# Parallel transformer block: layer norm, grouped-query attention, gated feed-forward network

A Trainium2 kernel in raw Bass for eight cores, and a series of changes to it. Each change is traced through the code, then its result is given.

A prologue normalises sixteen row tiles, transposes them on TensorE into `xn`, and projects keys, values and queries, staging the results to DRAM scratch. The feed-forward part then runs 96 units for each of two row halves; each unit forms a 2×2 block product from seven products, whose weight sums sit in two alternating buffers `wab`, built either by accumulating DMAs or by VectorE. Attention and the feed-forward units are Python generators, and the output projection `project` follows each of the last eight down units. Each engine has its own instruction list, and order between engines comes only from tokens: every `op` adds 1 to its engine's semaphore, every `dma` adds 16 to a lane, and `wait` records the count that is needed.

## The inputs

The reference program's inputs, by name, type and shape, before any split over the cores:

~~~text
L0_attn_x: float32 [8, 2048, 2048]
L0_attn_W_q: float32 [2048, 2048]
L0_attn_W_k: float32 [2048, 512]
L0_attn_W_v: float32 [2048, 512]
L0_attn_W_o: float32 [2048, 2048]
L0_ffn_w_gate: int8 [2048, 8192]
L0_ffn_w_up: int8 [2048, 8192]
L0_ffn_w_down: int8 [8192, 2048]
L0_ffn_s_gate: float32 [8192]
L0_ffn_s_up: float32 [8192]
L0_ffn_s_down: float32 [2048]
~~~

## The kernel

This version passes the check below. Parts that the changes do not touch are left out, as marked.

~~~python
import contextlib
import math
import numpy as np
import concourse.bass as bass
import concourse.mybir as mybir
from concourse.bass_utils import run_bass_kernel_spmd
F32 = mybir.dt.float32
BF16 = mybir.dt.bfloat16
I8 = mybir.dt.int8
AF = mybir.ActivationFunctionType
ALU = mybir.AluOpType
AX = mybir.AxisListType
S = 2048
D = 2048
H = 16
G = 4
DC = 16
HB = 8
NT = 4
TS = 512
IC = 64
NP = 2
RING = 7
WO_RING = 6
CH = 4
UNITS = 96
LEAD = 80
LAST = 87 * 56 - 28
STEPS = 260
NEG_CBOUND = -1.02 / (2.0 * math.sqrt(128.0))
INV_SQRT_HD = 1.0 / math.sqrt(128.0)
W11, W22, WS2, WS5, WS6, WS7, WS1 = range(7)
X11, X22, XP1, XM3, XM4, XP6, XP7 = range(7)
class Sem:
    def __init__(self, h):
        self.h = h
        self.n = 0
def build_program():
    nc = bass.Bass("TRN2", target_bir_lowering=False)
    dt = nc.dram_tensor
    x_nat = dt("x_nat", [S, D], F32, kind="ExternalInput").ap()
    xTd = dt("xT", [D, S], F32, kind="ExternalInput").ap()
    wqd = dt("wq", [H, 128, DC, 128], F32, kind="ExternalInput").ap()
    wkd = dt("wk", [G, 128, DC, 128], F32, kind="ExternalInput").ap()
    wvd = dt("wv", [128, DC, 512], F32, kind="ExternalInput").ap()
    wod = dt("wo", [DC, 128, DC, 128], F32, kind="ExternalInput").ap()
    wgd = dt("wg8", [IC // 2, 128, 6, HB, 128], I8, kind="ExternalInput").ap()
    wud = dt("wu8", [IC // 2, 128, 6, HB, 128], I8, kind="ExternalInput").ap()
    wdd = dt("wd8", [CH * HB, 128, 6, HB, 128], I8, kind="ExternalInput").ap()
    sgd = dt("sg", [128, IC], F32, kind="ExternalInput").ap()
# ... lines 51 to 63 left out
    def wait(eng, *tokens):
        for tok in tokens:
            if tok is None:
                continue
            sem, val = tok
            if val > 0 and waited[eng].get(id(sem), 0) < val:
                waited[eng][id(sem)] = val
                streams[eng].append(lambda e, h=sem.h, v=val: e.wait_ge(h, v))
    stack = contextlib.ExitStack()
    with stack:
        mksem = lambda name: Sem(stack.enter_context(nc.semaphore(name)))
        done_by = {"t": mksem("s_t"), "v": mksem("s_v"), "s": mksem("s_s"), "g": mksem("s_g")}
        def op(eng, build):
            sem = done_by[eng]
            sem.n += 1
            streams[eng].append(lambda e, b=build, h=sem.h: b(e).then_inc(h, 1))
            return (sem, sem.n)
        def dma(eng, lane, build):
            lane.n += 16
            streams[eng].append(lambda e, b=build, h=lane.h: b(e).then_inc(h, 16))
            return (lane, lane.n)
        def mm(out, lhsT, rhs, start, stop):
            streams["t"].append(lambda t, o=out, l=lhsT, r=rhs, a=start, z=stop: t.matmul(
                o, l, r, start=a, stop=z, skip_group_check=True))
        def mm_last(out, lhsT, rhs, start, stop):
            return op("t", lambda t, o=out, l=lhsT, r=rhs, a=start, z=stop: t.matmul(
                o, l, r, start=a, stop=z, skip_group_check=True))
        top = [nc.sbuf_base + 31 & ~31]
        def place(name, shape, dtype, offset=None):
            size = 4 if dtype == F32 else 2
            for n in shape[1:]:
                size *= n
            if offset is None:
                offset = top[0]
                top[0] += size + 31 & ~31
            return nc.alloc_sbuf_tensor_at(name, shape, dtype, offset=offset)
        def region(size):
            at = top[0]
            top[0] += size
            return at
        KB = 1024
# ... lines 105 to 114 left out
        a_kv = region(16 * KB)
        a_et = region(16 * KB)
        a_sm = region(14 * KB)
        a_ring = region(28 * KB)
# ... lines 119 to 125 left out
        cos_sb = [place("cos_sb%d" % i, [128, TS], F32, a_kv + 4 * KB * i) for i in range(NT)]
        sin_sb = [place("sin_sb%d" % i, [128, TS], F32, a_kv + 4 * KB * i + 2 * KB) for i in range(NT)]
        rpa = [place("rpa%d" % i, [128, TS], F32, a_sm + 4 * KB * i) for i in range(2)]
        rpb = [place("rpb%d" % i, [128, TS], F32, a_sm + 4 * KB * i + 2 * KB) for i in range(2)]
        sqb = [place("sqb%d" % i, [128, TS], BF16, a_sm + 8 * KB + KB * i) for i in range(2)]
        kst = [place("kst%d" % i, [128, TS], BF16, a_sm + 10 * KB + KB * i) for i in range(2)]
        vst = [place("vst%d" % i, [128, TS], BF16, a_et + KB * i) for i in range(2)]
        at = [a_et + 2 * KB]
        def small(name, shape, dtype=F32):
            size = 4 if dtype == F32 else 2
            for n in shape[1:]:
                size *= n
            at[0] += size + 31 & ~31
            assert at[0] <= a_et + 16 * KB
            return place(name, shape, dtype, at[0] - (size + 31 & ~31))
        ident = small("ident_sb", [128, 128], BF16)
        sg_sb = small("sg_sb", [128, IC])
# ... lines 143 to 168 left out
        att = [[place("att0", [128, HB, TS], BF16, a_kv), place("att0b", [128, HB, TS], BF16, a_kv + 8 * KB)],
               [place("att1", [128, HB, TS], BF16, a_et), place("att1b", [128, HB, TS], BF16, a_sm)]]
        wo_sb = [place("wo_sb%d" % i, [128, DC, 128], BF16, a_r[0] + 8 * KB * (XP6, XP7, XP1)[i // 2] + 4 * KB * (i % 2))
                 for i in range(WO_RING)]
        ps_s = stack.enter_context(nc.psum_tensor("ps_s", [128, 2, 512], F32))
        ps_av = stack.enter_context(nc.psum_tensor("ps_av", [128, 512], F32))
        ps_m = stack.enter_context(nc.psum_tensor("ps_m", [128, 512], F32))
        lanes = lambda name, n: [mksem("l_%s%d" % (name, i)) for i in range(n)]
        l_ring = lanes("ring", RING)
        l_w = [lanes("wa", 3), lanes("wb", 3)]
        l_x = lanes("x", 4)
        l_const = mksem("l_const")
        l_id = mksem("l_id")
        l_wv = mksem("l_wv")
        l_cs = lanes("cs", NT)
        l_kst = lanes("kst", 2)
        l_vst = lanes("vst", 2)
        l_spill = lanes("spill", 2)
        l_xop = lanes("xop", 7)
        l_kv = lanes("kv", 2)
        l_qr = lanes("qr", 2)
        l_ao = lanes("ao", 2)
        l_att = lanes("att", 2)
        l_wo = lanes("wo", WO_RING)
        l_init = mksem("l_init")
        l_final = mksem("l_final")
        l_out = lanes("out", 3)
        class Blocks:
            def __init__(self, sources, first, gates):
                self.sources, self.first, self.gates = sources, first, gates
                self.loaded, self.used = [], []
            def request(self, n):
                while len(self.loaded) <= min(n, len(self.sources) - 1):
                    k = len(self.loaded)
                    i = (self.first + k) % RING
                    wait("g", *([self.used[k - RING]] if k >= RING else self.gates[i]))
                    self.loaded.append(dma("g", l_ring[i], lambda g, d=ring[i], s=self.sources[k]: g.dma_start(
                        d[:], s)))
            def take(self, n):
                wait("t", self.loaded[n])
                return ring[(self.first + n) % RING]
            def release(self, n, done):
                assert n == len(self.used)
                self.used.append(done)
                self.request(n + RING)
        units = []
        for c in range(CH):
            for i in range(c * HB, c * HB + HB):
                units += [("gate", i)] * (i == 0 or i % HB > 0) + [("up", i)]
            units += [("gate", c * HB + HB)] * (c + 1 < CH) + [("down", c * HB + j) for j in range(HB)]
        assert len(units) == UNITS == 96
        quarters = {"gate": wgd, "up": wud, "down": wdd}
        w_free = [[None] * 4, [None] * 4]
        w_ready = [[None] * 5, [None] * 5]
        PLAIN, CROSS, SUM67, DIFF, SUM5 = range(5)
        units *= NP
        def set_of(u):
            return u % 2
        def on_vector(u):
            kinds = [kind for kind, i in units[max(u - 2, 0):u + 1]]
            return u == 1 or "down" in kinds[:-1] or kinds[-2:] == ["up", "down"]
        def load_operands(u, k):
            s, (kind, i) = set_of(u), units[u]
            first = 2 if k == CROSS else 0
            src = quarters[kind][i][:, first:first + 2]
            wait("g", w_free[s][k])
            w_ready[s][k] = dma("g", l_w[s][k], lambda g: g.dma_start(wab[s][:, 2 * k:2 * k + 2], src))
        def add_operands(u, k):
            s, (kind, i) = set_of(u), units[u]
            first = 4 if k == CROSS else 2
            src = quarters[kind][i][:, first:first + 2]
            wait("g", w_ready[s][k])
            w_ready[s][k] = dma("g", l_w[s][k], lambda g: g.dma_start(
                wab[s][:, 2 * k:2 * k + 2], src, accum_op=ALU.add))
            if k == CROSS:
                w_ready[s][SUM5] = w_ready[s][CROSS]
        def sum_operands(u, k):
            s = set_of(u)
            w = wab[s]
            wait("v", w_ready[s][PLAIN])
            if k == DIFF:
                wait("v", w_free[s][DIFF])
                build = lambda v: v.tensor_sub(w[:, WS1], w[:, W11], w[:, W22])
            if k == SUM67:
                wait("v", w_ready[s][CROSS], w_free[s][SUM67])
                build = lambda v: v.tensor_add(w[:, WS6:WS7 + 1], w[:, W11:W22 + 1], w[:, WS2:WS5 + 1])
            if k == CROSS:
                wait("v", w_ready[s][SUM67])
                build = lambda v: v.tensor_add(w[:, WS2], w[:, WS2], w[:, W22])
            if k == SUM5:
                build = lambda v: v.tensor_add(w[:, WS5], w[:, WS5], w[:, W11])
            w_ready[s][k] = op("v", build)
        op("g", lambda g: g.memset(ones[:], 1.0))
        op("g", lambda g: g.memset(eps_sb[:], 1e-5))
        consts = op("g", lambda g: g.memset(isq_sb[:], INV_SQRT_HD))
        id_loaded = dma("g", l_id, lambda g: g.dma_start(ident[:], idd))
        wait("s", consts)
        op("s", lambda s: s.activation(spare[:, 0:1], isq_sb[:], AF.Sqrt, bias=eps_sb[:]))
        wait("t", consts, id_loaded)
        x_free = [None] * 4
        x_loaded = [None] * 16
        def load_x(i):
            wait("y", x_free[i % 4])
            x_loaded[i] = dma("y", l_x[i % 4], lambda y, b=i % 4, r=i * 128: y.dma_start(
                x_t[b][:], x_nat[r:r + 128, :]))
        for i in range(4):
            load_x(i)
        cs_loaded = [None] * NT
        def load_cs(t):
            dma("y", l_cs[t], lambda y: y.dma_start(cos_sb[t][:], cosd[:, t * TS:t * TS + TS]))
            cs_loaded[t] = dma("y", l_cs[t], lambda y: y.dma_start(sin_sb[t][:], sind[:, t * TS:t * TS + TS]))
        proj = Blocks([wkd[g] for g in range(G)] + [wqd[h] for h in range(H)], 1, [[]] * RING)
        wait("g", x_loaded[1])
        proj.request(0)
        wait("g", x_loaded[3])
        proj.request(3)
        st6_free = [None] * 2
# ... lines 286 to 290 left out
        t_turn = [0]
        def ln_stats(i):
            p, q = i // 2 % 2, i % 2
            wait("v", x_loaded[i], st6_free[q], nmr_free[p])
            for c in range(4):
                last = op("v", lambda v, b=i % 4, cc=c, qq=i % 2: v.bn_stats(
                    st6[qq][:, cc, :], x_t[b][:, cc * 512:cc * 512 + 512]))
            wait("v", last)
            st6_free[q] = op("v", lambda v, pp=p, qq=q: v.bn_aggr(mv[pp][:, qq, :], st6[qq][:]))
            return st6_free[q]
        def ln_scale(p, lo_, n, stats):
            wait("s", stats)
            root = op("s", lambda s: s.activation(
                std[p][:, lo_:lo_ + n], mv[p][:, lo_:lo_ + n, 1], AF.Sqrt, bias=eps_sb[:]))
            wait("v", root)
            r = op("v", lambda v: v.reciprocal(rstd[p][:, lo_:lo_ + n], std[p][:, lo_:lo_ + n]))
            wait("v", r)
            for k in range(lo_, lo_ + n):
                last = op("v", lambda v, kk=k: v.tensor_scalar(
                    nmr[p][:, kk:kk + 1], mv[p][:, kk, 0:1], rstd[p][:, kk:kk + 1], -1.0,
                    ALU.mult, ALU.mult))
            nmr_free[p] = last
            return last
        def ln_apply(i, scale_ready):
            p, q = i // 2 % 2, i % 2
            wait("s", scale_ready, x_loaded[i], rows_free[i % 4])
            rows_ready[i] = op("s", lambda s: s.activation(
                xn_tm[i % 4][:], x_t[i % 4][:], AF.Identity,
                bias=nmr[p][:, q:q + 1], scale=rstd[p][:, q:q + 1]))
            x_free[i % 4] = rows_ready[i]
        def ln_transpose(i, halves):
            t, sub = i // 4, i % 4
            wait("t", rows_ready[i])
            for half in range(2):
                b = t_turn[0] % 2
                t_turn[0] += 1
                wait("t", t_free[b])
                for k in range(8):
                    done = op("t", lambda t_, bb=b, kk=k, d=half * 8 + k, q=i % 4: t_.transpose(
                        ps_t[bb][:, kk, :], xn_tm[q][:, d * 128:d * 128 + 128], ident[:]))
                eng = halves[half]
                wait(eng, done)
                dst = xn[t][:, half * 8:half * 8 + 8, sub * 128:sub * 128 + 128]
                if eng == "v":
                    t_free[b] = op("v", lambda v, d=dst, bb=b: v.tensor_copy(d, ps_t[bb][:]))
                else:
                    t_free[b] = op("s", lambda s, d=dst, bb=b: s.activation(d, ps_t[bb][:], AF.Copy))
                cols_ready[i][half] = t_free[b]
            rows_free[i % 4] = done
            if i % 4 == 3 and t >= NP:
                for a in range(4):
                    wait("y", *cols_ready[4 * t + a])
                spilled[t - NP] = dma("y", l_spill[t - NP], lambda y: y.dma_start(xscr[t - NP], xn[t][:]))
        spilled = [None, None]
        m_free = [None]
        av_free = [None]
        s_free = [None, None]
        with contextlib.ExitStack() as pro:
            ps_t = [pro.enter_context(nc.psum_tensor("ps_t%d" % i, [128, 8, 128], BF16)) for i in range(2)]
            ps_k = [pro.enter_context(nc.psum_tensor("ps_k%d" % i, [128, 512], F32)) for i in range(2)]
            banks = [ps_k[0], ps_k[1], ps_av]
            bank_free = [(), (), ()]
            b_turn = [0]
            rp_free = [None, None]
            sq_free = [None, None]
            st_free = [None, None]
            vs_free = [None, None]
            behind = []
            def norms(left):
                while len(behind) > left:
                    squared, k, dst = behind.pop(0)
                    wait("t", squared, m_free[0])
                    summed = mm_last(ps_m[:], ones[:], sqb[k][:], True, True)
                    sq_free[k] = summed
                    wait("v", summed)
                    m_free[0] = op("v", lambda v, d=dst: v.reduce_max(d, ps_m[:], axis=AX.X))
            def rotated(n, t, dst, biggest, between=()):
                w = proj.take(n)
                b, r = b_turn[0] % 3, b_turn[0] % 2
                b_turn[0] += 1
                bank = banks[b]
                wait("t", *bank_free[b])
                for a in range(4 * t, 4 * t + 4):
                    wait("t", *cols_ready[a])
                for d in range(DC - 1):
                    mm(bank[:], w[:, d, :], xn[t][:, d, :], d == 0, False)
                done = mm_last(bank[:], w[:, DC - 1, :], xn[t][:, DC - 1, :], False, True)
                norms(1)
                for f in between:
                    f()
                wait("v", done, cs_loaded[t], rp_free[r])
                op("v", lambda v: v.tensor_mul(rpa[r][:], bank[:], cos_sb[t][:]))
                op("v", lambda v: v.tensor_mul(rpb[r][0:64, :], bank[64:128, :], sin_sb[t][0:64, :]))
                freed = op("v", lambda v: v.tensor_mul(rpb[r][64:128, :], bank[0:64, :], sin_sb[t][64:128, :]))
                wait("s", freed, sq_free[r])
                squared = op("s", lambda s: s.activation(sqb[r][:], bank[:], AF.Square))
                behind.append((squared, r, biggest))
                bank_free[b] = (squared,)
                wait("g", freed, st_free[r])
                rp_free[r] = op("g", lambda g: g.tensor_add(kst[r][:], rpa[r][:], rpb[r][:]))
                wait("y", rp_free[r])
                st_free[r] = dma("y", l_kst[r], lambda y: y.dma_start(dst, kst[r][:]))
                return done
            def v_rows(t, sub, between=()):
                vb, tc = sub % 2, 4 * t + sub
                wait("t", wv_loaded, s_free[vb])
                for d in range(DC - 1):
                    mm(ps_s[:, vb, :], xn[t][:, d, sub * 128:sub * 128 + 128], wv_sb[:, d, :], d == 0, False)
                done = mm_last(ps_s[:, vb, :], xn[t][:, DC - 1, sub * 128:sub * 128 + 128],
                               wv_sb[:, DC - 1, :], False, True)
                norms(1)
                for f in between:
                    f()
                wait("s", done, vs_free[vb])
                s_free[vb] = op("s", lambda s: s.activation(vst[vb][:], ps_s[:, vb, :], AF.Copy))
                wait("y", s_free[vb])
                vs_free[vb] = dma("y", l_vst[vb], lambda y: y.dma_start(
                    vscr[:, :, tc, :], vst[vb][:].rearrange("p (g d) -> p g d", g=G)))
                return done
            def keys(t, g, between=()):
                done = rotated(g, t, kscr[g][:, t * TS:t * TS + TS], kmaxs[:, g, t:t + 1], between)
                if t == NT - 1:
                    proj.release(g, done)
                return done
            def ln_stage(t, j):
                i = 4 * t
                if j in (0, 1, 2, 3):
                    if j == 2:
                        ln_apply(i + 1, pair_scale[0])
                        load_next(i + 1)
                    ln_stats(i + j)
                    if j % 2:
                        pair_scale[0] = ln_scale((i + j) // 2 % 2, 0, 2, st6_free[1])
                        ln_apply(i + j - 1, pair_scale[0])
                        load_next(i + j - 1)
                if j == 4:
                    ln_apply(i + 3, pair_scale[0])
                    load_next(i + 3)
                if j >= 4:
                    ln_transpose(i + j - 4, ("s", "s"))
            def load_next(i):
                if i + 4 < 16:
                    load_x(i + 4)
            pair_scale = [None]
            stage = lambda t, j: (lambda: ln_stage(t, j))
            for i in range(4):
                stats = ln_stats(i)
                ln_apply(i, ln_scale(i // 2 % 2, i % 2, 1, stats))
                load_x(i + 4)
                if i == 0:
                    load_cs(0)
                if i:
                    ln_transpose(i - 1, ("s", "s") if i < 3 else ("v", "v"))
            ln_transpose(3, ("s", "v"))
            load_cs(1)
            ln_stage(1, 0)
            ln_stage(1, 1)
            keys(0, 0, [stage(1, 2), stage(1, 3)])
            wait("g", x_loaded[7])
            wv_loaded = dma("g", l_wv, lambda g: g.dma_start(wv_sb[:], wvd))
            keys(0, 1, [stage(1, 4)])
            keys(0, 2, [stage(1, 5)])
            ln_stage(1, 6)
            keys(0, 3, [stage(1, 7)])
            for dst, src in ((sg_sb, sgd), (su_sb, sud), (sd_sb, sdd)):
                scales = dma("y", l_const, lambda y, d=dst, s=src: y.dma_start(d[:], s))
            groups = [(keys, 1, k) for k in range(4)] + [(v_rows, t, k) for t in (0, 1) for k in range(4)]
            groups += [(what, t, k) for t in (2, 3) for what in (keys, v_rows) for k in range(4)]
            for n, (what, t, k) in enumerate(groups):
                v_last = what(t, k, [stage(2 + n // 8, n % 8)] if n < 16 else ())
                if n == 4:
                    load_cs(2)
                    load_cs(3)
                if n == 11:
                    wait("g", x_loaded[15])
                    proj.request(RING - 1)
            wait("v", scales)
            op("v", lambda v: v.tensor_scalar_mul(sgh[:], sg_sb[:], 0.5))
            wait("v", (done_by["v"], done_by["v"].n))
            scale_tables = op("v", lambda v: v.tensor_mul(sgu[:], sgh[:], su_sb[:]))
            wait("v", scale_tables)
            wait("s", scales)
            pair_rows = (rows_ready[15], rows_free[3], v_last)
            wait("s", *pair_rows)
            wait("v", *pair_rows)
            X = xop
            xop_ready = []
            sums = [(XP1, xn[0], 0, xn[1], HB, ALU.add), (XM3, xn[1], 0, xn[1], HB, ALU.subtract),
                    (XM4, xn[0], HB, xn[0], 0, ALU.subtract), (XP6, xn[0], 0, xn[1], 0, ALU.add),
                    (XP7, xn[0], HB, xn[1], HB, ALU.add)]
            for h in range(H):
# ... lines 482 to 484 left out
                if h == 0:
                    xop_ready.append(op("s", lambda s: s.activation(X[:, X11], xn[0][:, 0:HB, :], AF.Copy)))
                    xop_ready.append(op("s", lambda s: s.activation(X[:, X22], xn[1][:, HB:DC, :], AF.Copy)))
                if h % 2 and sums:
                    slot, one, d1, two, d2, how = sums.pop(0)
                    xop_ready.append(op("v", lambda v, s=slot, a=one, i=d1, b=two, k=d2, f=how: v.tensor_tensor(
                        X[:, s], a[:, i:i + HB, :], b[:, k:k + HB, :], f)))
                if h == 10:
                    op("s", lambda s: s.activation(spare[:, 1:2], isq_sb[:], AF.Exp))
                if h == 10:
                    w_free[0][:2] = proj.used[13:15]
                    load_operands(0, PLAIN)
                    load_operands(0, CROSS)
                if h == 11:
                    w_free[0][SUM67] = proj.used[15]
                    load_operands(0, SUM67)
                    add_operands(0, CROSS)
                if h == 12:
                    w_free[0][DIFF] = proj.used[16]
                    sum_operands(0, DIFF)
                    add_operands(0, SUM67)
                if h == 14:
                    w_free[1][:2] = proj.used[17:19]
                    load_operands(1, PLAIN)
                    load_operands(1, CROSS)
                init = dma("y", l_init, lambda y, d=h * 128: y.dma_start(outd[d:d + 128, :], xTd[d:d + 128, :]))
            w_free[1][2:] = [proj.used[19]] * 2
            pro_free = [[t_free[0]], [t_free[1]], list(bank_free[0]), list(bank_free[1])]
            av_free[0] = bank_free[2][0]
            def finish_norms():
                norms(0)
                wait("v", m_free[0])
                kmax_ready = op("v", lambda v: v.reduce_max(kmax[:], kmaxs[:], axis=AX.X))
                wait("v", kmax_ready)
                for g in range(G):
                    bias_ready = op("v", lambda v, g=g: v.tensor_scalar(
                        bias[:, g], qmaxs[:, g], kmax[:, g:g + 1], NEG_CBOUND, ALU.add, ALU.mult))
                wait("s", bias_ready)
                wait("g", bias_ready)
        ps_f = [stack.enter_context(nc.psum_tensor("ps_f%d" % i, [128, 512], F32)) for i in range(4)]
# ... lines 525 to 528 left out
        def take_ost():
            b = ost_turn[0] % 3
            ost_turn[0] += 1
            return b
        def add_to_output(p, dc, b, cols, written):
            wait("g", written, out_last.get((p, dc), init))
            t0 = 2 * p * TS
            out_last[p, dc] = ost_free[b] = dma("g", l_out[b], lambda g: g.dma_start(
                outd[dc * 128:dc * 128 + 128, t0 + cols.start * TS:t0 + cols.stop * TS].rearrange(
                    "q (t s) -> q t s", s=TS), ost[b][:, cols], accum_op=ALU.add))
# ... lines 539 to 542 left out
        x_read = [None]
        wo_banks = [(ps_s[:, 0, :], []), (ps_s[:, 1, :], []), (ps_av[:], []), (ps_m[:], [])]
        wo_done = [None]
        def ffn(p, x_ready, att_ready, hooks):
# ... lines 547 to 554 left out
            wo_gates = [None] * 3
            def request_wo(n):
                i = n % WO_RING
                wait("g", wo_used[n - WO_RING] if n >= WO_RING else wo_gates[i // 2])
                wo_loaded.append(dma("g", l_wo[i], lambda g, f=wod[n ^ 1]: g.dma_start(wo_sb[i][:], f)))
            def project(j):
                if (p, j) == (NP - 1, HB - 1):
                    wait("y", (done_by["v"], done_by["v"].n), out_last[p, DC - 2])
                    final_loaded = dma("y", l_final, lambda y: y.dma_start(
                        final[:], outd[(DC - 2) * 128:(DC - 1) * 128, S // 2:].rearrange("q (t s) -> q t s", s=TS)))
                if j == 0:
                    request_wo(2)
                    request_wo(3)
                for n in (2 * j, 2 * j + 1):
                    dc = n ^ 1
                    b = staged.pop(dc)
                    plain = (p, n) == (NP - 1, DC - 1)
                    if plain:
                        wait("v", ost_written[dc, 0], ost_written[dc, 1], final_loaded)
                        ost_written[dc, 0] = ost_written[dc, 1] = op("v", lambda v: v.tensor_add(
                            ost[b][:], ost[b][:], final[:]))
                    w = wo_sb[n % WO_RING]
                    for tile in range(2):
                        bank, free = wo_banks[(2 * n + tile) % 4]
                        wait("t", wo_loaded[n], *free, *att_ready[tile])
                        for k in range(DC):
                            how = (bank, w[:, k, :], att[tile][k // HB][:, k % HB, :], k == 0, k == DC - 1)
                            if k < DC - 1:
                                mm(*how)
                                yield
                        done = mm_last(*how)
                        while later:
# ... lines 587 to 591 left out
                        if plain:
                            wait("y", added)
                            dma("y", l_final, lambda y, b=b, t=tile: y.dma_start(
                                outd[dc * 128:dc * 128 + 128, (2 * p + t) * TS:(2 * p + t + 1) * TS], ost[b][:, t]))
                        if n == DC - 1 and tile == 0:
                            kv_free[:] = [[done], [done]]
                        if tile == 0:
                            yield
                    wo_used.append(done)
                    if n + 4 < DC:
                        request_wo(n + 4)
                    if not plain:
                        add_to_output(p, dc, b, slice(0, 2), added)
                    if n in hooks:
                        hooks[n](done)
                    yield
                wo_done[0] = done
            def product(u, slot, piece, x, bank, start, stop, needs):
                w = wab[set_of(u)]
                X = fop if units[u][0] == "down" else xop
                wait("t", w_ready[set_of(u)][piece], *needs, *([fop_ready[x]] if X is fop else x_ready[x]))
                for d in range(HB - 1):
                    mm(ps_f[bank][:], w[:, slot, d, :], X[:, x, d, :], start and d == 0, False)
                    yield
                done = mm_last(ps_f[bank][:], w[:, slot, HB - 1, :], X[:, x, HB - 1, :], False, stop)
                due, later[:] = later[:], []
                for f in due:
                    f()
                return done
            def on_u(build):
                wait("v", u_last[0])
                u_last[0] = op("v", build)
                return u_last[0]
            def gate_result(ic, k, src, ready, freed):
                def squash():
                    wait("s", ready, th_free[k])
                    tanh = op("s", lambda s: s.activation(
                        th[k][:], src[:], AF.Tanh, scale=sgh[:, ic:ic + 1]))
                    def close():
                        wait("v", ready, tanh)
                        th_ready[k] = op("v", lambda v: v.scalar_tensor_tensor(
                            th[k][:], th[k][:], 1.0, src[:], ALU.add, ALU.mult))
                        freed(th_ready[k])
                    later.append(close)
# ... lines 636 to 647 left out
                def combine(dst, one, two, how):
                    wait("v", fop_ready[one], fop_ready[two])
                    fop_ready[dst] = op("v", lambda v: v.tensor_tensor(
                        fop[:, dst, i, :], fop[:, one, i, :], fop[:, two, i, :], how))
# ... lines 652 to 661 left out
                def scale():
                    b = staged[dc] = staged[dc] if dc in staged else take_ost()
                    wait("s", ready, ost_free[b])
                    written = op("s", lambda s: s.activation(
                        ost[b][:, tile, :], src[:], AF.Identity, scale=sd_sb[:, dc:dc + 1]))
                    freed(written)
                    if j // HB == CH - 1:
                        ost_written[dc, tile] = written
                    elif tile == 0:
                        del staged[dc]
                        later.append(lambda: add_to_output(p, dc, b, slice(0, 2), written))
                later.append(scale)
            def result(u, k, bank, ready, freed):
                kind, i = units[u]
                if kind == "down":
                    down_result(i, k, ps_f[bank], ready, freed)
                else:
                    (gate_result if kind == "gate" else up_result)(2 * i + k // 2, k, ps_f[bank], ready, freed)
            def from_u(u, k, bank, sign, done):
                wait("v", done, u_last[0])
                c = op("v", lambda v: v.tensor_tensor(ps_f[bank][:], ps_f[bank][:], U[:], sign))
                def freed(tok):
                    f_free[bank] = [tok]
                result(u, k, bank, c, freed)
            def to_u(u, k, bank, done):
                take = lambda v: v.tensor_sub(U[:], U[:], ps_f[bank][:])
                def freed(tok):
                    f_free[bank] = [tok if units[u][0] == "down" else on_u(take)]
                if units[u][0] == "down":
                    wait("v", done)
                    done = on_u(take)
                result(u, k, bank, done, freed)
            def adds(u, k):
                if u < NP * UNITS and not on_vector(u):
                    add_operands(u, k)
            def sums(u, k):
                if u < NP * UNITS and (k == DIFF or on_vector(u)):
                    sum_operands(u, k)
            def loads(u, k):
                if u < NP * UNITS and not (k == SUM67 and on_vector(u)):
                    load_operands(u, k)
            for u in range(p * UNITS, p * UNITS + UNITS):
                A, B, C, Dk = roles
                free = w_free[set_of(u)]
                kind, i = units[u]
                last_up = (kind, i) == ("up", IC // 2 - 1)
                done = yield from product(u, W11, PLAIN, XM3, A, True, False, f_free[A])
                wait("s", done, m3_free[0])
                copied = op("s", lambda s, b=A: s.activation(m3[:], ps_f[b][:], AF.Copy))
                yield
                done = yield from product(u, WS2, CROSS, X11, B, True, False, f_free[B])
                wait("v", done, copied)
                m2_read = m3_free[0] = on_u(lambda v, a=B: v.tensor_add(U[:], m3[:], ps_f[a][:]))
                adds(u + 1, CROSS)
                yield
                done = yield from product(u, WS1, DIFF, XP1, C, True, True, f_free[C])
                free[DIFF] = done
                if last_up:
                    wo_gates[2] = done
                wait("v", done)
                m1_read = on_u(lambda v, c=C: v.tensor_add(U[:], U[:], ps_f[c][:]))
                sums(u + 1, DIFF)
                yield
                done = yield from product(u, WS6, SUM67, XP6, Dk, True, True, f_free[Dk])
                if last_up:
                    wo_gates[0] = done
                    request_wo(0)
                    request_wo(1)
                from_u(u, 3, Dk, ALU.subtract, done)
                adds(u + 1, SUM67)
                sums(u + 1, SUM67)
                yield
                done = yield from product(u, WS5, SUM5, X22, A, False, True, [copied])
                free[CROSS] = m5_done = done
                loads(u + 2, CROSS)
                to_u(u, 1, A, done)
                sums(u + 1, CROSS)
                yield
                done = yield from product(u, W22, PLAIN, XM4, B, False, True, [m2_read])
                free[PLAIN] = done
                loads(u + 2, PLAIN)
                to_u(u, 2, B, done)
                sums(u + 1, SUM5)
                yield
                done = yield from product(u, WS7, SUM67, XP7, C, True, True, [m1_read])
                free[SUM67] = done
                loads(u + 2, SUM67)
                if kind == "down" and i % HB == HB - 1:
                    fop_read[0] = done
                if last_up:
                    x_read[0] = wo_gates[1] = done
                from_u(u, 0, C, ALU.add, done)
                roles[:] = [Dk, A, B, C]
                yield
                if kind == "down" and i // HB == CH - 1:
                    yield from project(i % HB)
        kv_free = [[], []]
        qr_free = [None, None]
# ... lines 760 to 764 left out
        def attention(p):
            kv_ready = [None] * G
            qr_ready = [None, None]
            def load_kv(g):
                b = g % 2
                wait("y", *kv_free[b])
                dma("y", l_kv[b], lambda y: y.dma_start(kr[b][:], kscr[g]))
                kv_ready[g] = dma("y", l_kv[b], lambda y: y.dma_start(vt[b][:], vscr[:, g]))
            def load_qr(j):
                g, r, t = j // 8, j % 8 // 2, 2 * p + j % 2
                wait("y", qr_free[j % 2])
                qr_ready[j % 2] = dma("y", l_qr[j % 2], lambda y: y.dma_start(qr[j % 2][:], qscr[r * G + g, t]))
# ... lines 777 to 793 left out
            def evacuate(av_done):
                wait("s", av_done, avs_free[0])
                av_free[0] = op("s", lambda s: s.activation(av_sb[:], ps_av[:], AF.Copy))
                return av_free[0]
            def split(j, acc, summed):
                wait("g", summed)
                f = op("g", lambda g: g.tensor_add(acc[:, 0:TS], acc[:, 0:TS], acc[:, TS:]))
                wait("g", f, hl_free[0])
                f = op("g", lambda g: g.tensor_copy(hi[:], acc[:, 0:TS]))
                wait("g", f)
                acc_free[j % 2] = op("g", lambda g: g.tensor_sub(lo[:], acc[:, 0:TS], hi[:]))
                return acc_free[j % 2]
            def total(c):
                wait("t", c["parts"], m_free[0])
                mm(ps_m[:], ones[:], hi[:], True, False)
                hl_free[0] = mm_last(ps_m[:], ones[:], lo[:], False, True)
                invert(c, 0)
            def invert(c, half):
                wait("v", hl_free[0])
                cols = slice(half * 256, half * 256 + 256)
                c["inverse"] = op("v", lambda v: v.reciprocal(ps_m[:, cols], ps_m[:, cols]))
            def normalise(c):
                j = c["j"]
                h, t = j % 8 // 2 * G + j // 8, 2 * p + j % 2
                wait("v", c["av"], c["inverse"], ao_free[j % 2])
                avs_free[0] = m_free[0] = op("v", lambda v: v.tensor_mul(ao[j % 2][:], av_sb[:], ps_m[:]))
                wait("y", avs_free[0])
                ao_free[j % 2] = dma("y", l_ao[j % 2], lambda y: y.dma_start(ascr[t, :, h, :], ao[j % 2][:]))
            ending = {4: total, 5: lambda c: invert(c, 1), 6: normalise}
            for j in range(32):
# ... lines 824 to 826 left out
                for i in range(8):
                    k = (8 * j + i) % 4
                    wait("t", *s_free)
                    wait("t", qr_ready[j % 2], kv_ready[g])
                    mm(ps_s[:, 0, :], kr[b][:, 256 * i:256 * i + 128], q[:], True, True)
# ... lines 832 to 845 left out
                    else:
                        eng = "v" if i < 3 else "g"
                        wait(eng, e, *((first_e, acc_free[j % 2]) if i == 1 else (summed,)))
                        one = expT[:, (k + 3) % 4, :] if i == 1 else acc[:]
                        summed = op(eng, lambda x, d=acc, o=one, kk=k: x.tensor_add(d[:], o, expT[:, kk, :]))
# ... lines 851 to 876 left out
        for p in range(NP):
# ... lines 878 to 882 left out
            if p + 1 < NP:
                next_ready = {}
                def load_raw(slot, src):
                    def load(used):
                        wait("y", x_read[0], *spilled)
                        next_ready[slot] = [dma("y", l_xop[slot], lambda y: y.dma_start(xop[:, slot], src))]
                    return load
                def combine(used, dst, one, two, how):
                    wait("v", used, *next_ready[one], *next_ready[two])
                    next_ready[dst] = [op("v", lambda v: v.tensor_tensor(xop[:, dst], xop[:, one], xop[:, two], how))]
                def combined(*whats):
                    def run(used):
                        for what in whats:
                            combine(used, *what)
                    return run
# ... lines 898 to 930 left out
            def _(t):
                for f in streams["t"]:
                    f(t)
            @block_.vector
            def _(v):
                for f in streams["v"]:
                    f(v)
            @block_.scalar
            def _(s):
                for f in streams["s"]:
                    f(s)
            @block_.gpsimd
            def _(g):
                for f in streams["g"]:
                    f(g)
            @block_.sync
            def _(y):
                for f in streams["y"]:
                    f(y)
# ... lines 950 to 962 left out
    def quarters(w):
        w = w.transpose(0, 4, 1, 2, 3, 5)
        return np.ascontiguousarray(np.stack(
            [w[:, :, a, b] for a, b in ((0, 0), (1, 1), (1, 0), (0, 1), (1, 1), (0, 0))], axis=2))
# ... lines 967 to 1004 left out
~~~

## The check

Each version is built for the chip and then run in the instruction-level simulator with its race detector on. The run must end, and the outputs must be finite and agree with the reference within bounds. A version can fail by a data race (a PSUM bank conflict among them), a semaphore race, a deadlock, NaN or inf, wrong values, a read of memory that it has not written, or a refusal by the build. The simulator fills memory that was never written with NaN and refuses most reads of bytes that still belong to an earlier tile.

## Change 1, to the kernel above

This one passes the check and is taken as given; a later change starts from it.

~~~diff
--- before.py
+++ after.py
@@ -129,8 +129,8 @@
         rpb = [place("rpb%d" % i, [128, TS], F32, a_sm + 4 * KB * i + 2 * KB) for i in range(2)]
         sqb = [place("sqb%d" % i, [128, TS], BF16, a_sm + 8 * KB + KB * i) for i in range(2)]
         kst = [place("kst%d" % i, [128, TS], BF16, a_sm + 10 * KB + KB * i) for i in range(2)]
-        vst = [place("vst%d" % i, [128, TS], BF16, a_et + KB * i) for i in range(2)]
-        at = [a_et + 2 * KB]
+        vst = [place("vst%d" % i, [128, TS], BF16, a_et + KB * i) for i in range(4)]
+        at = [a_et + 4 * KB]
         def small(name, shape, dtype=F32):
             size = 4 if dtype == F32 else 2
             for n in shape[1:]:
~~~

## Change 2, to the kernel above

This one passes the check and is taken as given; a later change starts from it.

~~~diff
--- before.py
+++ after.py
@@ -24,7 +24,7 @@
 WO_RING = 6
 CH = 4
 UNITS = 96
-LEAD = 80
+LEAD = 56
 LAST = 87 * 56 - 28
 STEPS = 260
 NEG_CBOUND = -1.02 / (2.0 * math.sqrt(128.0))
@@ -219,14 +219,13 @@
         assert len(units) == UNITS == 96
         quarters = {"gate": wgd, "up": wud, "down": wdd}
         w_free = [[None] * 4, [None] * 4]
-        w_ready = [[None] * 5, [None] * 5]
-        PLAIN, CROSS, SUM67, DIFF, SUM5 = range(5)
+        w_ready = [[None] * 4, [None] * 4]
+        PLAIN, CROSS, SUM67, DIFF = range(4)
         units *= NP
         def set_of(u):
             return u % 2
         def on_vector(u):
-            kinds = [kind for kind, i in units[max(u - 2, 0):u + 1]]
-            return u == 1 or "down" in kinds[:-1] or kinds[-2:] == ["up", "down"]
+            return u > 0 and units[u - 1][0] == "down"
         def load_operands(u, k):
             s, (kind, i) = set_of(u), units[u]
             first = 2 if k == CROSS else 0
@@ -240,24 +239,18 @@
             wait("g", w_ready[s][k])
             w_ready[s][k] = dma("g", l_w[s][k], lambda g: g.dma_start(
                 wab[s][:, 2 * k:2 * k + 2], src, accum_op=ALU.add))
-            if k == CROSS:
-                w_ready[s][SUM5] = w_ready[s][CROSS]
-        def sum_operands(u, k):
+        def sum_operands(u):
             s = set_of(u)
             w = wab[s]
-            wait("v", w_ready[s][PLAIN])
-            if k == DIFF:
-                wait("v", w_free[s][DIFF])
-                build = lambda v: v.tensor_sub(w[:, WS1], w[:, W11], w[:, W22])
-            if k == SUM67:
+            wait("v", w_ready[s][PLAIN], w_free[s][DIFF])
+            w_ready[s][DIFF] = op("v", lambda v: v.tensor_sub(w[:, WS1], w[:, W11], w[:, W22]))
+            if on_vector(u):
                 wait("v", w_ready[s][CROSS], w_free[s][SUM67])
-                build = lambda v: v.tensor_add(w[:, WS6:WS7 + 1], w[:, W11:W22 + 1], w[:, WS2:WS5 + 1])
-            if k == CROSS:
+                w_ready[s][SUM67] = op("v", lambda v: v.tensor_add(
+                    w[:, WS6:WS7 + 1], w[:, W11:W22 + 1], w[:, WS2:WS5 + 1]))
                 wait("v", w_ready[s][SUM67])
-                build = lambda v: v.tensor_add(w[:, WS2], w[:, WS2], w[:, W22])
-            if k == SUM5:
-                build = lambda v: v.tensor_add(w[:, WS5], w[:, WS5], w[:, W11])
-            w_ready[s][k] = op("v", build)
+                op("v", lambda v: v.tensor_add(w[:, WS2], w[:, WS2], w[:, W22]))
+                w_ready[s][CROSS] = op("v", lambda v: v.tensor_add(w[:, WS5], w[:, WS5], w[:, W11]))
         op("g", lambda g: g.memset(ones[:], 1.0))
         op("g", lambda g: g.memset(eps_sb[:], 1e-5))
         consts = op("g", lambda g: g.memset(isq_sb[:], INV_SQRT_HD))
@@ -501,7 +494,7 @@
                     add_operands(0, CROSS)
                 if h == 12:
                     w_free[0][DIFF] = proj.used[16]
-                    sum_operands(0, DIFF)
+                    sum_operands(0)
                     add_operands(0, SUM67)
                 if h == 14:
                     w_free[1][:2] = proj.used[17:19]
@@ -509,6 +502,7 @@
                     load_operands(1, CROSS)
                 init = dma("y", l_init, lambda y, d=h * 128: y.dma_start(outd[d:d + 128, :], xTd[d:d + 128, :]))
             w_free[1][2:] = [proj.used[19]] * 2
+            load_operands(1, SUM67)
             pro_free = [[t_free[0]], [t_free[1]], list(bank_free[0]), list(bank_free[1])]
             av_free[0] = bank_free[2][0]
             def finish_norms():
@@ -562,9 +556,6 @@
                     wait("y", (done_by["v"], done_by["v"].n), out_last[p, DC - 2])
                     final_loaded = dma("y", l_final, lambda y: y.dma_start(
                         final[:], outd[(DC - 2) * 128:(DC - 1) * 128, S // 2:].rearrange("q (t s) -> q t s", s=TS)))
-                if j == 0:
-                    request_wo(2)
-                    request_wo(3)
                 for n in (2 * j, 2 * j + 1):
                     dc = n ^ 1
                     b = staged.pop(dc)
@@ -598,8 +589,8 @@
                         if tile == 0:
                             yield
                     wo_used.append(done)
-                    if n + 4 < DC:
-                        request_wo(n + 4)
+                    if n + WO_RING < DC:
+                        request_wo(n + WO_RING)
                     if not plain:
                         add_to_output(p, dc, b, slice(0, 2), added)
                     if n in hooks:
@@ -694,9 +685,6 @@
             def adds(u, k):
                 if u < NP * UNITS and not on_vector(u):
                     add_operands(u, k)
-            def sums(u, k):
-                if u < NP * UNITS and (k == DIFF or on_vector(u)):
-                    sum_operands(u, k)
             def loads(u, k):
                 if u < NP * UNITS and not (k == SUM67 and on_vector(u)):
                     load_operands(u, k)
@@ -720,7 +708,8 @@
                     wo_gates[2] = done
                 wait("v", done)
                 m1_read = on_u(lambda v, c=C: v.tensor_add(U[:], U[:], ps_f[c][:]))
-                sums(u + 1, DIFF)
+                if u + 1 < NP * UNITS:
+                    sum_operands(u + 1)
                 yield
                 done = yield from product(u, WS6, SUM67, XP6, Dk, True, True, f_free[Dk])
                 if last_up:
@@ -729,19 +718,16 @@
                     request_wo(1)
                 from_u(u, 3, Dk, ALU.subtract, done)
                 adds(u + 1, SUM67)
-                sums(u + 1, SUM67)
                 yield
-                done = yield from product(u, WS5, SUM5, X22, A, False, True, [copied])
+                done = yield from product(u, WS5, CROSS, X22, A, False, True, [copied])
                 free[CROSS] = m5_done = done
                 loads(u + 2, CROSS)
                 to_u(u, 1, A, done)
-                sums(u + 1, CROSS)
                 yield
                 done = yield from product(u, W22, PLAIN, XM4, B, False, True, [m2_read])
                 free[PLAIN] = done
                 loads(u + 2, PLAIN)
                 to_u(u, 2, B, done)
-                sums(u + 1, SUM5)
                 yield
                 done = yield from product(u, WS7, SUM67, XP7, C, True, True, [m1_read])
                 free[SUM67] = done
@@ -750,6 +736,8 @@
                     fop_read[0] = done
                 if last_up:
                     x_read[0] = wo_gates[1] = done
+                    for n in range(2, WO_RING):
+                        request_wo(n)
                 from_u(u, 0, C, ALU.add, done)
                 roles[:] = [Dk, A, B, C]
                 yield
~~~

## Change 3, on top of change 1

~~~diff
--- before.py
+++ after.py
@@ -182,7 +182,7 @@
         l_wv = mksem("l_wv")
         l_cs = lanes("cs", NT)
         l_kst = lanes("kst", 2)
-        l_vst = lanes("vst", 2)
+        l_vst = lanes("vst", 4)
         l_spill = lanes("spill", 2)
         l_xop = lanes("xop", 7)
         l_kv = lanes("kv", 2)
@@ -354,7 +354,7 @@
             rp_free = [None, None]
             sq_free = [None, None]
             st_free = [None, None]
-            vs_free = [None, None]
+            vs_free = [None] * 4
             behind = []
             def norms(left):
                 while len(behind) > left:
@@ -399,40 +399,32 @@
                 done = mm_last(ps_s[:, vb, :], xn[t][:, DC - 1, sub * 128:sub * 128 + 128],
                                wv_sb[:, DC - 1, :], False, True)
                 norms(1)
+                wait("s", done, vs_free[sub])
+                s_free[vb] = op("s", lambda s: s.activation(vst[sub][:], ps_s[:, vb, :], AF.Copy))
+                wait("y", s_free[vb])
+                vs_free[sub] = dma("y", l_vst[sub], lambda y: y.dma_start(
+                    vscr[:, :, tc, :], vst[sub][:].rearrange("p (g d) -> p g d", g=G)))
                 for f in between:
                     f()
-                wait("s", done, vs_free[vb])
-                s_free[vb] = op("s", lambda s: s.activation(vst[vb][:], ps_s[:, vb, :], AF.Copy))
-                wait("y", s_free[vb])
-                vs_free[vb] = dma("y", l_vst[vb], lambda y: y.dma_start(
-                    vscr[:, :, tc, :], vst[vb][:].rearrange("p (g d) -> p g d", g=G)))
                 return done
             def keys(t, g, between=()):
                 done = rotated(g, t, kscr[g][:, t * TS:t * TS + TS], kmaxs[:, g, t:t + 1], between)
                 if t == NT - 1:
                     proj.release(g, done)
                 return done
-            def ln_stage(t, j):
-                i = 4 * t
-                if j in (0, 1, 2, 3):
-                    if j == 2:
-                        ln_apply(i + 1, pair_scale[0])
-                        load_next(i + 1)
-                    ln_stats(i + j)
-                    if j % 2:
-                        pair_scale[0] = ln_scale((i + j) // 2 % 2, 0, 2, st6_free[1])
-                        ln_apply(i + j - 1, pair_scale[0])
-                        load_next(i + j - 1)
-                if j == 4:
-                    ln_apply(i + 3, pair_scale[0])
-                    load_next(i + 3)
-                if j >= 4:
-                    ln_transpose(i + j - 4, ("s", "s"))
-            def load_next(i):
-                if i + 4 < 16:
-                    load_x(i + 4)
-            pair_scale = [None]
-            stage = lambda t, j: (lambda: ln_stage(t, j))
+            seen = {}
+            def look(i):
+                def run():
+                    seen[i] = ln_stats(i)
+                return run
+            def rows(i):
+                def run():
+                    ln_apply(i, ln_scale(i // 2 % 2, i % 2, 1, seen[i]))
+                    if 8 <= i < 12:
+                        load_x(i + 4)
+                return run
+            def cols(i):
+                return lambda: ln_transpose(i, ("s", "v"))
             for i in range(4):
                 stats = ln_stats(i)
                 ln_apply(i, ln_scale(i // 2 % 2, i % 2, 1, stats))
@@ -443,25 +435,33 @@
                     ln_transpose(i - 1, ("s", "s") if i < 3 else ("v", "v"))
             ln_transpose(3, ("s", "v"))
             load_cs(1)
-            ln_stage(1, 0)
-            ln_stage(1, 1)
-            keys(0, 0, [stage(1, 2), stage(1, 3)])
-            wait("g", x_loaded[7])
+            look(4)()
+            rows(4)()
+            keys(0, 0)
+            wait("g", x_loaded[5])
             wv_loaded = dma("g", l_wv, lambda g: g.dma_start(wv_sb[:], wvd))
-            keys(0, 1, [stage(1, 4)])
-            keys(0, 2, [stage(1, 5)])
-            ln_stage(1, 6)
-            keys(0, 3, [stage(1, 7)])
+            keys(0, 1, [cols(4), look(5)])
+            keys(0, 2, [rows(5), look(6)])
+            keys(0, 3, [cols(5), rows(6), look(7)])
+            rows(7)()
+            cols(6)()
+            cols(7)()
             for dst, src in ((sg_sb, sgd), (su_sb, sud), (sd_sb, sdd)):
                 scales = dma("y", l_const, lambda y, d=dst, s=src: y.dma_start(d[:], s))
             groups = [(keys, 1, k) for k in range(4)] + [(v_rows, t, k) for t in (0, 1) for k in range(4)]
             groups += [(what, t, k) for t in (2, 3) for what in (keys, v_rows) for k in range(4)]
+            beside = {4: [look(8)], 5: [rows(8), look(9)], 6: [cols(8), rows(9), look(10)],
+                      7: [cols(9), rows(10), look(11)], 8: [cols(10), rows(11), look(12)],
+                      9: [cols(11), rows(12), look(13)], 10: [rows(13), look(14)], 11: [cols(12), rows(14), look(15)],
+                      12: [cols(13), rows(15)], 13: [cols(14)], 14: [cols(15)]}
             for n, (what, t, k) in enumerate(groups):
-                v_last = what(t, k, [stage(2 + n // 8, n % 8)] if n < 16 else ())
-                if n == 4:
-                    load_cs(2)
-                    load_cs(3)
-                if n == 11:
+                v_last = what(t, k, beside.get(n, ()))
+                if n < 2:
+                    load_x(2 * n + 8)
+                    load_x(2 * n + 9)
+                if n in (8, 13):
+                    load_cs(2 + n // 13)
+                if n == 13:
                     wait("g", x_loaded[15])
                     proj.request(RING - 1)
             wait("v", scales)
~~~

The change gives `v_rows` four staging buffers and semaphores, copies its result out before the `between` work, and replaces `ln_stage` with a per-tile `look`, `rows`, `cols` schedule. Two things are to be checked: whether each scheduled step and `load_x` follows the step that sets the token it waits on, and whether `vs_free[sub]` and `s_free[vb]` guard every reuse of `vst` and `ps_s`.

`look(i)` sets `seen[i]`; `rows(i)` reads it and sets `rows_ready[i]` and `x_free[i % 4]`; `cols(i)` reads `rows_ready[i]` and sets `rows_free[i % 4]`. Tiles 4 to 7 finish all three before the groups. Loads 8 to 11 follow groups 0 and 1, and `look(8)` stands in group 4. Loads 12 to 15 run inside `rows(8)` to `rows(11)`, groups 5 to 8, directly after `ln_apply` sets `x_free`; `look(12)` to `look(15)` stand in groups 8 to 11. Reuse of `xn_tm` holds too: `rows(12)` in group 9 follows `cols(8)` in group 6. `cols(11)` in group 9 precedes `keys` of tile group 2 at group 12, and `cols(15)` in group 14 precedes group 20; `load_cs(2)` after group 8 and `load_cs(3)` after group 13 precede those two groups as well.

`v_rows` runs 16 times, four per `sub`. Each copy after the first into `vst[sub]` waits on the previous store's whole count in `l_vst[sub]`: 16, 32, then 48, one store in flight per lane. The product waits on `s_free[vb]`, set by the copy two `v_rows` calls earlier, so no half of `ps_s` is overwritten unread.

Verdict: it passes the check.

Result: the version passed the check.

## Change 4, on top of change 2

~~~diff
--- before.py
+++ after.py
@@ -219,13 +219,14 @@
         assert len(units) == UNITS == 96
         quarters = {"gate": wgd, "up": wud, "down": wdd}
         w_free = [[None] * 4, [None] * 4]
-        w_ready = [[None] * 4, [None] * 4]
-        PLAIN, CROSS, SUM67, DIFF = range(4)
+        w_ready = [[None] * 5, [None] * 5]
+        PLAIN, CROSS, SUM67, DIFF, SUM5 = range(5)
         units *= NP
         def set_of(u):
             return u % 2
         def on_vector(u):
-            return u > 0 and units[u - 1][0] == "down"
+            kinds = [kind for kind, i in units[max(u - 2, 0):u + 1]]
+            return u == 1 or "down" in kinds[:-1] or kinds[-2:] == ["up", "down"]
         def load_operands(u, k):
             s, (kind, i) = set_of(u), units[u]
             first = 2 if k == CROSS else 0
~~~

The change adds a fifth `w_ready` entry named `SUM5` and widens `on_vector` to unit 1 and further units around the down projections. Two things are to be checked: whether `wab[1]`'s `SUM67` slots have ordered writers, given `load_operands(1, SUM67)` and `sum_operands(1)`, and whether `loads`, `adds` and `sum_operands` together form each newly selected unit's sums exactly once.

`load_operands(1, SUM67)` stands in the prologue and does not test `on_vector`. It starts a DMA on the GpSimd queue into slots 4 and 5 of `wab[1]`, `WS6` and `WS7`, which raises `l_w[1][2]` by 16. Now `on_vector(1)` is true, so during unit 0 `sum_operands(1)` writes the same two slots with a `tensor_add` on VectorE. Its waits are the `PLAIN` and `CROSS` loads, on `l_w[1][0]` and `l_w[1][1]`, and two `w_free` entries that are both `proj.used[19]`, a TensorE count. None names `l_w[1][2]`. The step that would have waited for this load, `adds(u + 1, SUM67)` in unit 0, is now skipped.

The two writes are therefore unordered: a data race. If the load lands second, `WS6` and `WS7` hold plain `W11` and `W22`, and the `w_ready` token that their products wait for is VectorE's, not the load's.

Other newly selected units, such as 26 and 88, are consistent: `loads` omits `SUM67`, `adds` omits both sums, and `sum_operands` forms each once. Of the newly selected units, unit 1 alone has loads outside `loads`.

Verdict: it fails with a data race.

Result: the version failed with a data race.

~~~text
RaceCondition: Single-core race (core 0)
WRITE(wab1_60) without proper synchronization with prior op WRITE(wab1_60) that updates l_wb2 to 16, but this WRITE only waited on l_wb2 >= 0. The prior op is SDMA packets on SWDGE queue 0 (qPoolDynamic) engines 0,1,2,3,4,5,6,7,8,9,10,11,12,13,14,15 (#29 on engine 0).
Prior Instruction I-29440 :  PL DMACopy out=[dt.bfloat16@wab1_60_set+4096:[[7168, 128], [1, 2048]]] in=[dt.int8@wu8_set:[[6144, 128], [1, 2048]]] queue=qPoolDynamic mode=Copy oob_is_err=True cce_op=AluOpType.bypass single_packet=False ant_dge_precooked=False  update:S[l_wb2]+=16
Current Instruction I-19382 : DVE TensorTensor out=[dt.bfloat16@wab1_60_set+4096:[[7168, 128], [1, 2048]]] in=[dt.bfloat16@wab1_60_set:[[7168, 128], [1, 2048]], dt.bfloat16@wab1_60_set+2048:[[7168, 128], [1, 2048]]] op=AluOpType.add  update:S[s_v]++1
~~~

## Change 5, on top of change 3

~~~diff
--- before.py
+++ after.py
@@ -399,13 +399,13 @@
                 done = mm_last(ps_s[:, vb, :], xn[t][:, DC - 1, sub * 128:sub * 128 + 128],
                                wv_sb[:, DC - 1, :], False, True)
                 norms(1)
-                wait("s", done, vs_free[sub])
-                s_free[vb] = op("s", lambda s: s.activation(vst[sub][:], ps_s[:, vb, :], AF.Copy))
-                wait("y", s_free[vb])
-                vs_free[sub] = dma("y", l_vst[sub], lambda y: y.dma_start(
-                    vscr[:, :, tc, :], vst[sub][:].rearrange("p (g d) -> p g d", g=G)))
                 for f in between:
                     f()
+                wait("s", done, vs_free[vb])
+                s_free[vb] = op("s", lambda s: s.activation(vst[vb][:], ps_s[:, vb, :], AF.Copy))
+                wait("y", s_free[vb])
+                vs_free[vb] = dma("y", l_vst[vb], lambda y: y.dma_start(
+                    vscr[:, :, tc, :], vst[vb][:].rearrange("p (g d) -> p g d", g=G)))
                 return done
             def keys(t, g, between=()):
                 done = rotated(g, t, kscr[g][:, t * TS:t * TS + TS], kmaxs[:, g, t:t + 1], between)
~~~

The change moves the copy and store in `v_rows` back after the `between` work and indexes `vst`, `l_vst` and `vs_free` by `vb` instead of `sub`. Two things are to be checked: whether `vs_free[vb]` makes each write of `vst[vb]` wait for the previous store from it, and whether `s_free[vb]` is set before the next product into that half of `ps_s` waits on it.

`v_rows` is called 16 times, in groups 4 to 11, 16 to 19 and 24 to 27, and `vb = sub % 2` alternates 0, 1, so each of `vst[0]` and `vst[1]` takes eight tiles. A copy into `vst[vb]` comes after `wait("s", done, vs_free[vb])`. That token is the store issued two `v_rows` calls before, with the lane's running total 16, 32 and so on to 112 for the eighth copy. The Trainium skill's DMA page says that the full count means all data landed, and only one store per lane is in flight. The store itself waits on `s_free[vb]`, the copy just made. No copy or store in `v_rows` uses entries 2 and 3 of the three lists.

The copy is appended after the `between` steps but before `v_rows` returns, so `s_free[vb]` is set when the second call later waits on it at its top. The `between` steps are recorded before the copy and wait only on tokens that already exist, so none can wait on the copy. The call between uses the other half of `ps_s`, a separate 2 KiB bank.

Verdict: it passes the check.

Result: the version passed the check.
